# Deeper vector product ring, rebalanced Pool and gather schedule, paced first-chunk loads, and d_part folded into x3 in the CIN tower

A Trainium2 kernel in raw Bass, reviewed for correctness before it was run.

## The reference

~~~python
import numpy as np
import jax
import jax.numpy as jnp
def _softmax(x, axis=-1):
    return jax.nn.softmax(x, axis=axis)
def _gelu(x):
    return jax.nn.gelu(x, approximate=True)
def _silu(x):
    return jax.nn.silu(x)
def _sigmoid(x):
    return jax.nn.sigmoid(x)
def _layernorm(x, axis=-1, eps=1e-05):
    m = jnp.mean(x, axis=axis, keepdims=True)
    v = jnp.var(x, axis=axis, keepdims=True)
    return (x - m) / jnp.sqrt(v + eps)
def _scatter_add(tgt, idx, src, axis=0):
    return tgt.at[idx].add(src)
def _segment_sum(src, seg, n):
    return jax.ops.segment_sum(src, seg, n)
kernel_name = 'mk_dlrm_tower_d1_rec_r8_2dd2ba'
def setup_inputs(seed: int=0):
    np.random.seed(seed)
    _w = jnp.asarray
    def _rec_inputs():
        import jax
        import jax.numpy as jnp
        _tk = jax.random.key(seed)
        dense_ctx = jax.random.normal(jax.random.fold_in(_tk, 190), (512, 16), jnp.float32)
        ids = jnp.stack([jax.random.randint(jax.random.fold_in(_tk, 200 + f), (512,), 0, v, jnp.int32) for f, v in enumerate([1000, 1250, 125000, 1000, 1000, 1000, 1000, 125000, 1000, 12500, 12500, 12500, 1000, 1000, 1250, 125000, 1250, 1250, 1000, 12500, 125000, 12500, 1250, 125000, 125000, 125000, 1000, 1000, 1250, 1000, 1000, 1250])], axis=1)
        tbl_0 = 0.05 * jax.random.normal(jax.random.fold_in(_tk, 500 + 0), (1000, 16), jnp.float32)
        tbl_1 = 0.05 * jax.random.normal(jax.random.fold_in(_tk, 500 + 1), (1250, 16), jnp.float32)
        tbl_2 = 0.05 * jax.random.normal(jax.random.fold_in(_tk, 500 + 2), (125000, 16), jnp.float32)
        tbl_3 = 0.05 * jax.random.normal(jax.random.fold_in(_tk, 500 + 3), (1000, 16), jnp.float32)
        tbl_4 = 0.05 * jax.random.normal(jax.random.fold_in(_tk, 500 + 4), (1000, 16), jnp.float32)
        tbl_5 = 0.05 * jax.random.normal(jax.random.fold_in(_tk, 500 + 5), (1000, 16), jnp.float32)
        tbl_6 = 0.05 * jax.random.normal(jax.random.fold_in(_tk, 500 + 6), (1000, 16), jnp.float32)
        tbl_7 = 0.05 * jax.random.normal(jax.random.fold_in(_tk, 500 + 7), (125000, 16), jnp.float32)
        tbl_8 = 0.05 * jax.random.normal(jax.random.fold_in(_tk, 500 + 8), (1000, 16), jnp.float32)
        tbl_9 = 0.05 * jax.random.normal(jax.random.fold_in(_tk, 500 + 9), (12500, 16), jnp.float32)
        tbl_10 = 0.05 * jax.random.normal(jax.random.fold_in(_tk, 500 + 10), (12500, 16), jnp.float32)
        tbl_11 = 0.05 * jax.random.normal(jax.random.fold_in(_tk, 500 + 11), (12500, 16), jnp.float32)
        tbl_12 = 0.05 * jax.random.normal(jax.random.fold_in(_tk, 500 + 12), (1000, 16), jnp.float32)
        tbl_13 = 0.05 * jax.random.normal(jax.random.fold_in(_tk, 500 + 13), (1000, 16), jnp.float32)
        tbl_14 = 0.05 * jax.random.normal(jax.random.fold_in(_tk, 500 + 14), (1250, 16), jnp.float32)
        tbl_15 = 0.05 * jax.random.normal(jax.random.fold_in(_tk, 500 + 15), (125000, 16), jnp.float32)
        tbl_16 = 0.05 * jax.random.normal(jax.random.fold_in(_tk, 500 + 16), (1250, 16), jnp.float32)
        tbl_17 = 0.05 * jax.random.normal(jax.random.fold_in(_tk, 500 + 17), (1250, 16), jnp.float32)
        tbl_18 = 0.05 * jax.random.normal(jax.random.fold_in(_tk, 500 + 18), (1000, 16), jnp.float32)
        tbl_19 = 0.05 * jax.random.normal(jax.random.fold_in(_tk, 500 + 19), (12500, 16), jnp.float32)
        tbl_20 = 0.05 * jax.random.normal(jax.random.fold_in(_tk, 500 + 20), (125000, 16), jnp.float32)
        tbl_21 = 0.05 * jax.random.normal(jax.random.fold_in(_tk, 500 + 21), (12500, 16), jnp.float32)
        tbl_22 = 0.05 * jax.random.normal(jax.random.fold_in(_tk, 500 + 22), (1250, 16), jnp.float32)
        tbl_23 = 0.05 * jax.random.normal(jax.random.fold_in(_tk, 500 + 23), (125000, 16), jnp.float32)
        tbl_24 = 0.05 * jax.random.normal(jax.random.fold_in(_tk, 500 + 24), (125000, 16), jnp.float32)
        tbl_25 = 0.05 * jax.random.normal(jax.random.fold_in(_tk, 500 + 25), (125000, 16), jnp.float32)
        tbl_26 = 0.05 * jax.random.normal(jax.random.fold_in(_tk, 500 + 26), (1000, 16), jnp.float32)
        tbl_27 = 0.05 * jax.random.normal(jax.random.fold_in(_tk, 500 + 27), (1000, 16), jnp.float32)
        tbl_28 = 0.05 * jax.random.normal(jax.random.fold_in(_tk, 500 + 28), (1250, 16), jnp.float32)
        tbl_29 = 0.05 * jax.random.normal(jax.random.fold_in(_tk, 500 + 29), (1000, 16), jnp.float32)
        tbl_30 = 0.05 * jax.random.normal(jax.random.fold_in(_tk, 500 + 30), (1000, 16), jnp.float32)
        tbl_31 = 0.05 * jax.random.normal(jax.random.fold_in(_tk, 500 + 31), (1250, 16), jnp.float32)
        _rk = jax.random.fold_in(_tk, 7)
        W_top1 = 0.0693375 * jax.random.normal(jax.random.fold_in(_tk, 801), (208, 512), jnp.float32)
        W_top2 = 0.0441942 * jax.random.normal(jax.random.fold_in(_tk, 802), (512, 256), jnp.float32)
        W_top3 = 0.0625 * jax.random.normal(jax.random.fold_in(_tk, 803), (256, 1), jnp.float32)
        b_top1 = jnp.zeros((512,), jnp.float32)
        b_top2 = jnp.zeros((256,), jnp.float32)
        return (dense_ctx, ids, tbl_0, tbl_1, tbl_2, tbl_3, tbl_4, tbl_5, tbl_6, tbl_7, tbl_8, tbl_9, tbl_10, tbl_11, tbl_12, tbl_13, tbl_14, tbl_15, tbl_16, tbl_17, tbl_18, tbl_19, tbl_20, tbl_21, tbl_22, tbl_23, tbl_24, tbl_25, tbl_26, tbl_27, tbl_28, tbl_29, tbl_30, tbl_31, W_top1, b_top1, W_top2, b_top2, W_top3)
    dense_ctx, ids, tbl_0, tbl_1, tbl_2, tbl_3, tbl_4, tbl_5, tbl_6, tbl_7, tbl_8, tbl_9, tbl_10, tbl_11, tbl_12, tbl_13, tbl_14, tbl_15, tbl_16, tbl_17, tbl_18, tbl_19, tbl_20, tbl_21, tbl_22, tbl_23, tbl_24, tbl_25, tbl_26, tbl_27, tbl_28, tbl_29, tbl_30, tbl_31, W_top1, b_top1, W_top2, b_top2, W_top3 = _rec_inputs()
    def _L0_rec_setup():
        import jax, jax.numpy as jnp
        import numpy as np
        B, M, D = (2048, 32, 16)
        LAYERS = [64, 64, 64]
        key = jax.random.key(seed)
        ks = jax.random.split(key, 4)
        inp = {'embeddings': jax.random.normal(ks[0], (B, M, D), dtype=jnp.float32)}
        hk_1 = M
        for i, hk in enumerate(LAYERS):
            scale = (2.0 / (M * hk_1 + hk)) ** 0.5
            inp[f'W{i}'] = jax.random.normal(ks[i + 1], (M, hk_1, hk), dtype=jnp.float32) * scale
            hk_1 = hk
        return inp
    _L0_rec_all = _L0_rec_setup()
    _L0_rec_in = {k: v for k, v in _L0_rec_all.items() if k in ('W0', 'W1', 'W2')}
    del _L0_rec_all
    return {'dense_ctx': dense_ctx, 'ids': ids, 'tbl_0': tbl_0, 'tbl_1': tbl_1, 'tbl_2': tbl_2, 'tbl_3': tbl_3, 'tbl_4': tbl_4, 'tbl_5': tbl_5, 'tbl_6': tbl_6, 'tbl_7': tbl_7, 'tbl_8': tbl_8, 'tbl_9': tbl_9, 'tbl_10': tbl_10, 'tbl_11': tbl_11, 'tbl_12': tbl_12, 'tbl_13': tbl_13, 'tbl_14': tbl_14, 'tbl_15': tbl_15, 'tbl_16': tbl_16, 'tbl_17': tbl_17, 'tbl_18': tbl_18, 'tbl_19': tbl_19, 'tbl_20': tbl_20, 'tbl_21': tbl_21, 'tbl_22': tbl_22, 'tbl_23': tbl_23, 'tbl_24': tbl_24, 'tbl_25': tbl_25, 'tbl_26': tbl_26, 'tbl_27': tbl_27, 'tbl_28': tbl_28, 'tbl_29': tbl_29, 'tbl_30': tbl_30, 'tbl_31': tbl_31, 'W_top1': W_top1, 'b_top1': b_top1, 'W_top2': W_top2, 'b_top2': b_top2, 'W_top3': W_top3, 'L0_rec_W0': _L0_rec_in['W0'], 'L0_rec_W1': _L0_rec_in['W1'], 'L0_rec_W2': _L0_rec_in['W2']}
def reference(dense_ctx, ids, tbl_0, tbl_1, tbl_2, tbl_3, tbl_4, tbl_5, tbl_6, tbl_7, tbl_8, tbl_9, tbl_10, tbl_11, tbl_12, tbl_13, tbl_14, tbl_15, tbl_16, tbl_17, tbl_18, tbl_19, tbl_20, tbl_21, tbl_22, tbl_23, tbl_24, tbl_25, tbl_26, tbl_27, tbl_28, tbl_29, tbl_30, tbl_31, W_top1, b_top1, W_top2, b_top2, W_top3, L0_rec_W0, L0_rec_W1, L0_rec_W2):
    import jax
    import jax.numpy as jnp
    def _L0_rec_ref(embeddings, W0, W1, W2):
        import jax, jax.numpy as jnp
        import numpy as np
        B, M, D = (2048, 32, 16)
        LAYERS = [64, 64, 64]
        x0 = embeddings
        xk = x0
        outs = []
        for W in (W0, W1, W2):
            xk = jax.nn.relu(jnp.einsum('bmd,bhd,mhk->bkd', x0, xk, W))
            outs.append(jnp.sum(xk, axis=2))
        return jnp.concatenate(outs, axis=1)
    e = jnp.stack([tbl_0[ids[:, 0]], tbl_1[ids[:, 1]], tbl_2[ids[:, 2]], tbl_3[ids[:, 3]], tbl_4[ids[:, 4]], tbl_5[ids[:, 5]], tbl_6[ids[:, 6]], tbl_7[ids[:, 7]], tbl_8[ids[:, 8]], tbl_9[ids[:, 9]], tbl_10[ids[:, 10]], tbl_11[ids[:, 11]], tbl_12[ids[:, 12]], tbl_13[ids[:, 13]], tbl_14[ids[:, 14]], tbl_15[ids[:, 15]], tbl_16[ids[:, 16]], tbl_17[ids[:, 17]], tbl_18[ids[:, 18]], tbl_19[ids[:, 19]], tbl_20[ids[:, 20]], tbl_21[ids[:, 21]], tbl_22[ids[:, 22]], tbl_23[ids[:, 23]], tbl_24[ids[:, 24]], tbl_25[ids[:, 25]], tbl_26[ids[:, 26]], tbl_27[ids[:, 27]], tbl_28[ids[:, 28]], tbl_29[ids[:, 29]], tbl_30[ids[:, 30]], tbl_31[ids[:, 31]]], axis=1)
    z = _L0_rec_ref(e, L0_rec_W0, L0_rec_W1, L0_rec_W2)
    z = z.reshape(z.shape[0], -1)
    h = jnp.concatenate([z, dense_ctx], axis=1)
    h = jnp.maximum(h @ W_top1 + b_top1, 0.0)
    h = jnp.maximum(h @ W_top2 + b_top2, 0.0)
    y = h @ W_top3
    return y
_drawn_inputs = setup_inputs
def setup_inputs(seed=0):
    import zlib
    import numpy as np
    out = dict(_drawn_inputs(seed))
    spreads = {'b_top1': (0.0, 2.0), 'b_top2': (0.0, 0.8)}
    factors = {'tbl_0': 8.0,
     'tbl_1': 8.0,
     'tbl_2': 8.0,
     'tbl_3': 8.0,
     'tbl_4': 8.0,
     'tbl_5': 8.0,
     'tbl_6': 8.0,
     'tbl_7': 8.0,
     'tbl_8': 8.0,
     'tbl_9': 8.0,
     'tbl_10': 8.0,
     'tbl_11': 8.0,
     'tbl_12': 8.0,
     'tbl_13': 8.0,
     'tbl_14': 8.0,
     'tbl_15': 8.0,
     'tbl_16': 8.0,
     'tbl_17': 8.0,
     'tbl_18': 8.0,
     'tbl_19': 8.0,
     'tbl_20': 8.0,
     'tbl_21': 8.0,
     'tbl_22': 8.0,
     'tbl_23': 8.0,
     'tbl_24': 8.0,
     'tbl_25': 8.0,
     'tbl_26': 8.0,
     'tbl_27': 8.0,
     'tbl_28': 8.0,
     'tbl_29': 8.0,
     'tbl_30': 8.0,
     'tbl_31': 8.0,
     'L0_rec_W0': 3.468,
     'L0_rec_W1': 8.0,
     'L0_rec_W2': 8.0,
     'dense_ctx': 7.331}
    for name, (base, spread) in spreads.items():
        noise = np.random.default_rng([zlib.crc32(name.encode()), seed]).standard_normal(out[name].shape)
        drawn = base * np.exp(spread * noise) if base else spread * noise
        out[name] = jnp.asarray(drawn.astype(out[name].dtype))
    for name, factor in factors.items():
        out[name] = (out[name] * factor).astype(out[name].dtype)
    return out
~~~

## The kernel before

This version passed the check below.

~~~python
from contextlib import ExitStack
import concourse.bass as bass
from concourse import mybir
B, M, D, K = 512, 32, 16, 64
P = 128
NCH = B // P
GRP = 512
PAIR = 2 * GRP
COLS = P * D
NT0 = M // 2 // 4 + 1
NQ = NT0 - 1
NT = M * K // P
TG = 2
NG = NT // TG
H1, H2 = 512, 256
RING_V = 4
RING_G = 2
RING_A = 2
class Plan:
    def __init__(self, phases, pool_tiles, gathers, l0_pair1, split, turn, spread, l0_pair0, sums):
        self.phases, self.pool_tiles = phases, pool_tiles
        self.gathers = gathers
        self.l0_pair1 = l0_pair1
        self.split, self.turn, self.spread = split, turn, spread
        self.l0_pair0 = l0_pair0
        self.sums = sums
        self.vector, self.pool = {}, {}
        v = g = 0
        for ph in phases:
            for t in range(NT):
                self.vector[ph, t], self.pool[ph, t] = v, g
                if self.by_pool(ph, t):
                    g += 1
                else:
                    v += 1
        self.vector_total, self.pool_total = v, g
    def by_pool(self, ph, t):
        return t in self.pool_tiles[ph]
    def vector_after(self, ph, t):
        return self.vector[ph, t] + (not self.by_pool(ph, t))
    def pool_after(self, ph, t):
        return self.pool[ph, t] + self.by_pool(ph, t)
WARM = 34
EARLY = 28
GATHERS_BEFORE = (5, 7)
BODY = Plan(phases=[(1, 0), (1, 1), (2, 0), (2, 1)],
            pool_tiles={(1, 0): (7, 13), (1, 1): (3, 7, 11, 14), (2, 0): (3, 7, 11, 14), (2, 1): (5, 11)},
            gathers={(1, 0): (7, 6), (1, 1): (4, 3, 0, 0), (2, 0): (0, 0, 0, 0)},
            l0_pair1=[((1, 0), t) for t in (0, 2, 4, 6, 8, 10)],
            split=[((1, 1), 11), ((1, 1), 14)], turn=((2, 0), 3), spread=[((2, 0), 9), ((2, 0), 11)],
            l0_pair0=[((2, 1), t) for t in (0, 2, 4, 6, 8, 10)],
            sums={((1, 0), 5): (0, 0), ((1, 1), 3): (0, 1), ((1, 1), 7): (1, 0), ((2, 0), 6): (1, 1),
                  ((2, 1), 6): (2, 0)})
FIRST = Plan(phases=[(1, 0), (2, 0), (1, 1), (2, 1)],
             pool_tiles={(1, 0): (13,), (2, 0): (4, 8, 11, 14), (1, 1): (2, 5, 8, 11, 14), (2, 1): (5, 11)},
             gathers={(1, 0): (20,), (2, 0): (0, 0, 0, 0), (1, 1): (0, 0, 0, 0, 0)},
             l0_pair1=[((1, 0), 7), ((1, 0), 9), ((1, 0), 11), ((1, 0), 13), ((2, 0), 0), ((2, 0), 0)],
             split=[((2, 0), 3), ((2, 0), 5)], turn=((2, 0), 8), spread=[((2, 0), 11), ((2, 0), 13)],
             l0_pair0=[((1, 1), 9), ((1, 1), 11), ((1, 1), 13), ((1, 1), 15), ((2, 1), 0), ((2, 1), 0)],
             sums={((1, 0), 5): (0, 0), ((2, 0), 6): (1, 0), ((2, 0), 9): (0, 1), ((1, 1), 6): (2, 0),
                   ((2, 1), 4): (1, 1)})
LAST = Plan(phases=BODY.phases,
            pool_tiles={(1, 0): (2, 5, 8, 11, 14), (1, 1): (2, 5, 8, 11, 14), (2, 0): (2, 5, 8, 11, 14),
                        (2, 1): (3, 6, 9, 12, 14)},
            gathers=None, l0_pair1=BODY.l0_pair1, split=[], turn=None, spread=[], l0_pair0=[], sums=BODY.sums)
SUM_BEFORE = ((1, 0), 3)
VN, GN = BODY.vector_total, BODY.pool_total
AN = 2 * NT0
assert VN % RING_V == 0 and GN % RING_G == 0 and AN % RING_A == 0
assert (FIRST.vector_total, FIRST.pool_total) == (VN, GN)
assert FIRST.phases[3] == BODY.phases[3] and FIRST.pool_tiles[2, 1] == BODY.pool_tiles[2, 1]
assert sum(sum(g) for g in FIRST.gathers.values()) == sum(sum(g) for g in BODY.gathers.values()) \
    == M - sum(GATHERS_BEFORE)
def cin_tower(nc, ids, tables, spread, w0, w0_t, w0_diag, w0_mh, w0_hm, w1, w2, w_top1, b_top1,
              w_top2, b_top2, w_top3, dense_t, out):
    f32, bf16, i32 = mybir.dt.float32, mybir.dt.bfloat16, mybir.dt.int32
    ALU, ACT, AX = mybir.AluOpType, mybir.ActivationFunctionType, mybir.AxisListType
    ctx = ExitStack()
    with ctx:
        def sb(name, shape, dt=f32):
            return ctx.enter_context(nc.sbuf_tensor(name, shape, dt))
        def ps(name, shape, dt=f32):
            return ctx.enter_context(nc.psum_tensor(name, shape, dt))
        def sem(name):
            return ctx.enter_context(nc.semaphore(name))
        x0_dram = nc.dram_tensor("x0_dram", (NCH, 2, M, PAIR), f32, kind="Internal").ap()
        x0b = sb("x0b", [P, 2, NT, PAIR])
        w1_sb = sb("w1_sb", [P, NT, K])
        w2_sb = sb("w2_sb", [P, NT, K])
        w0_sb = sb("w0_sb", [P, NT0, K])
        spread_sb = sb("spread_sb", [P, NT0 + 1, P], bf16)
        ids_all = sb("ids_all", [P, NCH, M], i32)
        ids_sb = sb("ids_sb", [P, M], i32)
        rows = sb("rows", [P, M, D])
        parts = sb("parts", [P, D, 4, M], bf16)
        parts_t = sb("parts_t", [P, COLS], bf16)
        x0_rows = sb("x0_rows", [2 * M, PAIR])
        x_pool = sb("x_pool", [P, 2, PAIR])
        z_v = sb("z_v", [P, RING_V, PAIR])
        z_g = sb("z_g", [P, RING_G, PAIR])
        z_a = sb("z_a", [P, RING_A, PAIR])
        x3 = sb("x3", [P, PAIR])
        features = sb("features", [P, 2, B])
        d_part = sb("d_part", [P, P])
        wt1_b = sb("wt1_b", [P, H1])
        b1_sb = sb("b1_sb", [P, H1 // P])
        b2_sb = sb("b2_sb", [P, H2 // P])
        early = x0b[:, 1, :, :].rearrange("p t c -> p (t c)")
        w0_all = early[0:M, 0:M * K]
        w0_all_t = early[0:M, M * K:2 * M * K]
        w0_sum = early[0:M, 2 * M * K:2 * M * K + K]
        w0_twice = early[0:M, 2 * M * K + K:2 * M * K + 2 * K]
        w0_add = early[:, 2 * M * K + 2 * K:2 * M * K + 2 * K + (NT0 - 1) * K].rearrange("p (t k) -> p t k", k=K)
        late = x0b[:, 0, :, :].rearrange("p t c -> p (t c)")
        wt1_a = late[:, 0:H1]
        wt2 = late[:, 3072:4096].rearrange("p (t n) -> p t n", n=H2)
        wt3 = late[:, 4096:4098]
        h1 = late[:, 5120:5120 + H1 // P * B].rearrange("p (t c) -> p t c", c=B)
        h2 = late[:, 7168:7168 + H2 // P * B].rearrange("p (t c) -> p t c", c=B)
        y_sb = late[:, 8192:8192 + P]
        acc = ps("acc", [P, 2, GRP])
        x_ps = ps("x_ps", [P, 2, PAIR])
        q_ps = ps("q_ps", [P, PAIR])
        turned = q_ps[:, :].bitcast(bf16)
        ids_in, ids_ready = sem("ids_in"), sem("ids_ready")
        consts_in, w0_in, w1_in, w2_in, top_in = (sem(n) for n in ("consts_in", "w0_in", "w1_in", "w2_in", "top_in"))
        zero_done, w0_step, w0_ready = sem("zero_done"), sem("w0_step"), sem("w0_ready")
        gathered = sem("gathered")
        part0_done, rest1_done, part1_done = sem("part0_done"), sem("rest1_done"), sem("part1_done")
        split_done = sem("split_done")
        turn_done, parts_t_done = sem("turn_done"), sem("parts_t_done")
        spread_done, x0_rows_done = sem("spread_done"), sem("x0_rows_done")
        x0_stored = [sem(f"x0_stored_{p}") for p in range(2)]
        x0b_in = [[sem(f"x0b_in_{p}_{g}") for g in range(NG)] for p in range(2)]
        q_ready = sem("q_ready")
        z_v_made, z_g_made, z_a_made = sem("z_v_made"), sem("z_g_made"), sem("z_a_made")
        z_v_free, z_g_free, z_a_free = sem("z_v_free"), sem("z_g_free"), sem("z_a_free")
        x_ps_done = [sem(f"x_ps_done_{p}") for p in range(2)]
        acts_out = [sem(f"acts_out_{p}") for p in range(2)]
        acts_free = [sem(f"acts_free_{p}") for p in range(2)]
        gathered_early = sem("gathered_early")
        top_b_in, part2_early = sem("top_b_in"), sem("part2_early")
        parts_t_first = sem("parts_t_first")
        x_ps_half = sem("x_ps_half")
        d_part_done = sem("d_part_done")
        mlp_mm, mlp_act, y_done, y_out = sem("mlp_mm"), sem("mlp_act"), sem("y_done"), sem("y_out")
        sp_step, pool_step = sem("sp_step"), sem("pool_step")
        def q_buffer(pair, j):
            return q_ps[:, :] if j % 2 == 1 else x_ps[:, pair, :]
        def layer0_z(n, first):
            return z_v[:, n % RING_V, :] if first else z_a[:, n % RING_A, :]
        def all_gathered(c):
            return 16 * M * (c + 1) - 16 * EARLY
        def steps_at(hooks, ph, t):
            for at, step in hooks:
                if at == (ph, t):
                    step()
        block = ctx.enter_context(nc.Block())
        @block.sync
        def _(sp):
            def x0_round_trip(c, first):
                def store(p):
                    sp.wait_ge(x0_rows_done, 2 * c + p + 1)
                    sp.sem_inc(sp_step, 1)
                    sp.dma_start(x0_dram[c, p], x0_rows[M * p:M * p + M, :]).then_inc(x0_stored[p], 16)
                store(0)
                if not first:
                    store(1)
                for p in range(2):
                    sp.wait_ge(x0_stored[p], 16 * (c + 1))
                    sp.sem_inc(sp_step, 1)
                    if first and p == 1:
                        sp.wait_ge(w0_ready, 1)
                    for g in range(NG):
                        if first and (p, g) == (0, 2):
                            store(1)
                        if not first:
                            t = TG * g + TG - 1
                            sp.wait_ge(z_v_made, (c - 1) * VN + BODY.vector_after((2, p), t))
                            sp.sem_inc(sp_step, 1)
                            sp.wait_ge(z_g_made, (c - 1) * GN + BODY.pool_after((2, p), t))
                            sp.sem_inc(sp_step, 1)
                        for t in range(TG * g, TG * (g + 1)):
                            src = x0_dram[c, p, 2 * t:2 * t + 2, :]
                            src = src.rearrange("m (o n) -> m o n", o=1).to_broadcast([2, K, PAIR])
                            sp.dma_start(x0b[:, p, t, :], src).then_inc(x0b_in[p][g], 16)
            sp.dma_start(ids_all[:, :, :], ids.rearrange("(c p) f -> p c f", p=P)).then_inc(ids_in, 16)
            x0_round_trip(0, True)
            with sp.Fori(0, NCH - 1) as c:
                x0_round_trip(c + 1, False)
            sp.wait_ge(z_v_made, (NCH - 1) * VN + LAST.vector_after((2, 0), NT - 1))
            sp.wait_ge(z_g_made, (NCH - 1) * GN + LAST.pool_after((2, 0), NT - 1))
            sp.dma_start(wt1_a, w_top1[0:P, :]).then_inc(top_in, 16)
            sp.dma_start(wt2, w_top2.rearrange("(t p) n -> p t n", p=P)).then_inc(top_in, 16)
            sp.dma_start(wt3, w_top3).then_inc(top_in, 16)
            sp.wait_ge(y_done, 1)
            sp.dma_start(out.rearrange("(c b) o -> c (o b)", b=P), y_sb[0:P:P // NCH, :]).then_inc(y_out, 16)
            sp.wait_ge(y_out, 16)
        @block.gpsimd
        def _(pool):
            def start_gathers(c):
                if isinstance(c, int) and c == 0:
                    pool.wait_ge(ids_in, 16)
                    pool.tensor_copy(ids_sb[:, :], ids_all[:, 0, :]).then_inc(ids_ready, 1)
                    pool.wait_ge(ids_ready, 1)
                    return
                pool.wait_ge(gathered, all_gathered(c - 1))
                pool.tensor_copy(ids_sb[:, :], ids_all[:, bass.ds(c, 1), :].rearrange("p c f -> p (c f)"))\
                    .then_inc(ids_ready, 1)
                pool.wait_ge(ids_ready, c + 1)
                pool.sem_inc(pool_step, 1)
                pool.wait_ge(split_done, c)
                pool.sem_inc(pool_step, 1)
            def gather(f, done=gathered):
                pool.indirect_dma_start(rows[:, f, :], None, tables[f],
                                        bass.IndirectOffsetOnAxis(ids_sb[:, f:f + 1], 0)).then_inc(done, 16)
            def phase(ph, c, count, field, gathers=None):
                layer, p = ph
                for n, t in enumerate(count.pool_tiles[ph]):
                    for _ in range(gathers[n] if gathers else 0):
                        gather(field)
                        field += 1
                    if n == 0:
                        pool.wait_ge(acts_out[p], 3 * c + layer + p)
                    pool.wait_ge(x0b_in[p][t // TG], 16 * TG * (c + 1))
                    k = count.pool[ph, t]
                    pool.wait_ge(z_g_free, c * GN + k + 1)
                    pool.tensor_tensor(z_g[:, k % RING_G, :], x_pool[:, p, :], x0b[:, p, t, :],
                                       ALU.mult).then_inc(z_g_made, 1)
                return field
            def from_layer1(c, count, field):
                for ph in count.phases[:3]:
                    field = phase(ph, c, count, field, count.gathers and count.gathers[ph])
            start_gathers(0)
            for f in range(M):
                gather(f, gathered_early if f < EARLY else gathered)
            start_gathers(1)
            for f in range(sum(GATHERS_BEFORE)):
                gather(f)
            from_layer1(0, FIRST, sum(GATHERS_BEFORE))
            with pool.Fori(1, NCH - 1) as c:
                start_gathers(c + 1)
                field = phase((2, 1), c - 1, BODY, 0, GATHERS_BEFORE)
                from_layer1(c, BODY, field)
            phase((2, 1), NCH - 2, BODY, 0)
            from_layer1(NCH - 1, LAST, 0)
            phase((2, 1), NCH - 1, LAST, 0)
        @block.scalar
        def _(act):
            act.dma_start(spread_sb[:, :, :], spread.rearrange("t k p -> k t p")).then_inc(consts_in, 16)
            act.dma_start(w0_sb[:, 0:NT0 - 1, :], w0_mh.rearrange("(t p) k -> p t k", p=P)).then_inc(w0_in, 16)
            act.dma_start(w0_add, w0_hm.rearrange("(t p) k -> p t k", p=P)).then_inc(w0_in, 16)
            act.dma_start(w0_all, w0.rearrange("m h k -> m (h k)")).then_inc(w0_in, 16)
            act.dma_start(w0_all_t, w0_t.rearrange("m h k -> m (h k)")).then_inc(w0_in, 16)
            act.dma_start(w0_twice, w0_diag).then_inc(w0_in, 16)
            act.dma_start(w1_sb[:, :, :], w1.rearrange("(t p) k -> p t k", p=P)).then_inc(w1_in, 16)
            act.dma_start(w2_sb[:, :, :], w2.rearrange("(t p) k -> p t k", p=P)).then_inc(w2_in, 16)
            act.wait_ge(zero_done, 4)
            act.dma_start(wt1_b[0:K + D, :], w_top1[P:3 * K + D, :]).then_inc(top_b_in, 16)
            act.dma_start(features[K:K + D, 1, :], dense_t).then_inc(top_b_in, 16)
            act.dma_start(b1_sb[:, :], b_top1).then_inc(consts_in, 16)
            act.dma_start(b2_sb[:, :], b_top2).then_inc(consts_in, 16)
            def part0(lo=0, hi=M):
                act.activation(parts[:, :, 0, lo:hi].rearrange("p d m -> p m d"), rows[:, lo:hi, :],
                               ACT.Copy).then_inc(part0_done, 1)
            def part1(lo=0, hi=M):
                act.activation(parts[:, :, 1, lo:hi].rearrange("p d m -> p m d"), rows[:, lo:hi, :],
                               ACT.Copy).then_inc(part1_done, 1)
            def turn(c, p):
                act.wait_ge(turn_done, 2 * c + p + 1)
                act.activation(parts_t[:, p * PAIR:(p + 1) * PAIR], turned[:, p * PAIR:(p + 1) * PAIR],
                               ACT.Copy).then_inc(parts_t_done, 1)
            def save_x0(c, p):
                act.wait_ge(spread_done, 2 * c + p + 1)
                act.activation(x0_rows[M * p:M * p + M, :], q_ps[0:M, :], ACT.Copy).then_inc(x0_rows_done, 1)
            def squares(c, p):
                first = isinstance(c, int) and (c, p) == (0, 0)
                for t in range(NT0):
                    n = p * NT0 + t
                    if not first:
                        act.wait_ge(z_a_free, c * AN + n + 1)
                    elif t >= RING_V:
                        act.wait_ge(z_a_free, RING_A + t - RING_V + 1)
                    if t < NQ:
                        act.wait_ge(q_ready, (c * 2 + p) * NQ + t + 1)
                        act.activation(layer0_z(n, first), q_buffer(p, t), ACT.Square).then_inc(z_a_made, 1)
                    else:
                        act.wait_ge(x0_rows_done, 2 * c + p + 1)
                        act.activation(layer0_z(n, first)[0:M, :], x0_rows[M * p:M * p + M, :],
                                       ACT.Square).then_inc(z_a_made, 1)
            def evict(layer, p, c, count=None):
                if layer == 0:
                    act.wait_ge(z_a_free, RING_A + c * AN + (p + 1) * NT0)
                else:
                    act.wait_ge(z_v_free, RING_V + c * VN + count.vector_after((layer, p), NT - 1))
                def relu(dst, half, groups=(0, 1)):
                    for grp in groups:
                        last = act.activation(dst[half * K:(half + 1) * K, grp * GRP:(grp + 1) * GRP],
                                              acc[grp * K:(grp + 1) * K, p, :], ACT.Relu)
                    return last
                if isinstance(c, int) and (c, layer, p) == (0, 0, 0):
                    relu(x_ps[:, p, :], 0, [0])
                    relu(x_ps[:, p, :], 1, [0]).then_inc(x_ps_done[p], 1)
                    act.wait_ge(x_ps_half, 1)
                elif layer < 2:
                    relu(x_ps[:, p, :], 0)
                    relu(x_ps[:, p, :], 1).then_inc(x_ps_done[p], 1)
                act.wait_ge(acts_free[p], 3 * c + layer + 1)
                if layer < 2:
                    relu(x_pool[:, p, :], 0)
                    relu(x_pool[:, p, :], 1).then_inc(acts_out[p], 1)
                else:
                    relu(x3, p).then_inc(acts_out[p], 1)
            act.sem_inc(acts_out[1], 1)
            act.wait_ge(gathered_early, 16 * EARLY)
            part0(0, EARLY)
            act.wait_ge(rest1_done, 1)
            part1(0, EARLY)
            act.wait_ge(gathered, all_gathered(0))
            part0(EARLY, M)
            act.wait_ge(rest1_done, 2)
            part1(EARLY, M)
            turn(0, 0)
            squares(0, 0)
            evict(0, 0, 0)
            def next_split(c):
                act.wait_ge(gathered, all_gathered(c + 1))
                part0()
                act.wait_ge(rest1_done, c + 3)
                part1()
            def next_x0(c):
                turn(c + 1, 0)
                turn(c + 1, 1)
                save_x0(c + 1, 0)
                save_x0(c + 1, 1)
            squares(0, 1)
            evict(1, 0, 0, FIRST)
            evict(0, 1, 0)
            next_split(0)
            act.wait_ge(x0_stored[1], 16)
            next_x0(0)
            evict(2, 0, 0, FIRST)
            squares(1, 0)
            evict(1, 1, 0, FIRST)
            evict(0, 0, 1)
            evict(2, 1, 0, FIRST)
            def chunk(c, count, last):
                squares(c, 1)
                evict(0, 1, c)
                evict(1, 0, c, count)
                if not last:
                    next_split(c)
                evict(1, 1, c, count)
                if not last:
                    next_x0(c)
                evict(2, 0, c, count)
                if not last:
                    squares(c + 1, 0)
                    evict(0, 0, c + 1)
                evict(2, 1, c, count)
            with act.Fori(1, NCH - 1) as c:
                chunk(c, BODY, False)
            chunk(NCH - 1, LAST, True)
            act.wait_ge(consts_in, 48)
            for n in range(H1 // P):
                act.wait_ge(mlp_mm, n + 1)
                act.activation(h1[:, n, :], x_ps[:, n // 2, (n % 2) * GRP:(n % 2 + 1) * GRP], ACT.Relu,
                               bias=b1_sb[:, n:n + 1]).then_inc(mlp_act, 1)
            for n in range(H2 // P):
                act.wait_ge(mlp_mm, H1 // P + n + 1)
                act.activation(h2[:, n, :], q_ps[:, n * GRP:(n + 1) * GRP], ACT.Relu,
                               bias=b2_sb[:, n:n + 1]).then_inc(mlp_act, 1)
            act.wait_ge(mlp_mm, (H1 + H2) // P + 1)
            act.activation(y_sb, acc[:, 0, 0:P], ACT.Copy).then_inc(y_done, 1)
        @block.vector
        def _(dve):
            dve.memset(parts[:, :, 3, :], 0.0).then_inc(zero_done, 1)
            dve.memset(w0_sb[:, NQ, :], 0.0).then_inc(zero_done, 1)
            dve.memset(wt1_b[K:P, :], 0.0).then_inc(zero_done, 1)
            dve.memset(features[K:P, 1, :], 0.0).then_inc(zero_done, 1)
            for p in range(2):
                dve.sem_inc(acts_free[p], 1)
            dve.wait_ge(w0_in, 80)
            w0_pairs = w0_sb[:, 0:NT0 - 1, :]
            dve.tensor_tensor(w0_pairs, w0_pairs, w0_add, ALU.add).then_inc(w0_step, 1)
            dve.tensor_tensor(w0_all, w0_all, w0_all_t, ALU.add).then_inc(w0_step, 1)
            dve.wait_ge(w0_step, 2)
            dve.tensor_scalar(w0_pairs, w0_pairs, 0.5, None, ALU.mult).then_inc(w0_step, 1)
            dve.tensor_reduce(w0_sum, w0_all.rearrange("m (h k) -> m k h", k=K), AX.X, ALU.add).then_inc(w0_step, 1)
            dve.tensor_scalar(w0_twice, w0_twice, 2.0, None, ALU.mult).then_inc(w0_step, 1)
            dve.wait_ge(w0_step, 5)
            twice = w0_sb[P - M:P, NT0 - 2, :]
            dve.tensor_scalar(twice, twice, 0.5, None, ALU.mult).then_inc(w0_step, 1)
            dve.wait_ge(zero_done, 2)
            dve.scalar_tensor_tensor(w0_sb[0:M, NT0 - 1, :], w0_sum, -0.5, w0_twice, ALU.mult,
                                     ALU.add).then_inc(w0_step, 1)
            dve.wait_ge(w0_step, 7)
            dve.sem_inc(w0_ready, 1)
            def split1(n, lo=0, hi=M):
                dve.wait_ge(part0_done, n)
                dve.tensor_tensor(rows[:, lo:hi, :], rows[:, lo:hi, :],
                                  parts[:, :, 0, lo:hi].rearrange("p d m -> p m d"),
                                  ALU.subtract).then_inc(rest1_done, 1)
            def split2(n, lo=0, hi=M):
                dve.wait_ge(part1_done, n)
                return dve.tensor_tensor(parts[:, :, 2, lo:hi].rearrange("p d m -> p m d"), rows[:, lo:hi, :],
                                         parts[:, :, 1, lo:hi].rearrange("p d m -> p m d"), ALU.subtract)
            def sums(layer, p, c):
                n = 3 * c + layer
                dve.wait_ge(acts_out[p], n + 1 + p)
                half = slice(K, P) if layer == 1 else slice(0, K)
                src = x3[p * K:(p + 1) * K, :] if layer == 2 else x_pool[half, p, :]
                src = src.rearrange("p (d b) -> p b d", b=P)
                dst = features[half, layer // 2, bass.ds(c * P, P)]
                if p == 0:
                    dve.tensor_reduce(dst, src, AX.X, ALU.add).then_inc(acts_free[p], 1)
                    return
                if not (isinstance(n, int) and n == 0):
                    dve.wait_ge(d_part_done, n)
                dve.tensor_reduce(d_part[half, :], src, AX.X, ALU.add).then_inc(acts_free[p], 1)
                dve.wait_ge(acts_free[p], n + 2)
                dve.tensor_tensor(dst, dst, d_part[half, :], ALU.add).then_inc(d_part_done, 1)
            def chunk(c, count, first, last):
                hooks = [(at, lambda lp=lp: sums(*lp, c)) for at, lp in count.sums.items()]
                if not first:
                    hooks.append((SUM_BEFORE, lambda: sums(2, 1, c - 1)))
                if not last:
                    hooks += [(count.split[0], lambda: split1(c + 3)),
                              (count.split[1], lambda: split2(c + 3).then_inc(split_done, 1))]
                for ph in count.phases:
                    layer, p = ph
                    for t in range(NT):
                        steps_at(hooks, ph, t)
                        if count.by_pool(ph, t):
                            continue
                        k = count.vector[ph, t]
                        if t == 0:
                            dve.wait_ge(x_ps_done[p], 2 * c + layer)
                        if count.vector[ph, TG * (t // TG)] == k:
                            dve.wait_ge(x0b_in[p][t // TG], 16 * TG * (c + 1))
                        dve.wait_ge(z_v_free, c * VN + k + 1)
                        dve.tensor_tensor(z_v[:, k % RING_V, :], x_ps[:, p, :], x0b[:, p, t, :],
                                          ALU.mult).then_inc(z_v_made, 1)
            split1(1, 0, EARLY)
            split2(1, 0, EARLY).then_inc(part2_early, 1)
            split1(2, EARLY, M)
            split2(2, EARLY, M).then_inc(split_done, 1)
            dve.wait_ge(turn_done, 2)
            dve.tensor_copy(parts_t[:, PAIR:COLS], turned[:, PAIR:COLS]).then_inc(parts_t_first, 1)
            for p in range(2):
                dve.wait_ge(spread_done, p + 1)
                dve.tensor_copy(x0_rows[M * p:M * p + M, :], x_ps[0:M, 1, :]).then_inc(x0_rows_done, 1)
            dve.wait_ge(z_a_free, RING_A + NT0)
            for half in range(2):
                last = dve.tensor_scalar(x_ps[half * K:(half + 1) * K, 0, GRP:PAIR], acc[K:P, 0, :], 0.0, None,
                                         ALU.max)
            last.then_inc(x_ps_half, 1)
            dve.wait_ge(x_ps_half, 1)
            chunk(0, FIRST, True, False)
            with dve.Fori(1, NCH - 1) as c:
                chunk(c, BODY, False, False)
            chunk(NCH - 1, LAST, False, True)
            sums(2, 1, NCH - 1)
        @block.tensor
        def _(pe):
            pe.wait_ge(consts_in, 48)
            pe.wait_ge(zero_done, 2)
            ident = spread_sb[:, NT0, :]
            pe.sem_inc(z_v_free, RING_V)
            pe.sem_inc(z_g_free, RING_G)
            pe.sem_inc(z_a_free, RING_A)
            def turn_parts(c):
                pe.wait_ge(split_done, c + 1)
                for p in range(2):
                    for d in range(p * D // 2, (p + 1) * D // 2):
                        last = pe.transpose(turned[:, d * P:(d + 1) * P],
                                            parts[:, d, :, :].rearrange("p k m -> p (k m)"), ident)
                    last.then_inc(turn_done, 1)
            def spread_to(dst, j, p):
                for n in range(2):
                    cols = slice(p * PAIR + n * GRP, p * PAIR + (n + 1) * GRP)
                    last = pe.matmul(dst[:, n * GRP:(n + 1) * GRP], spread_sb[:, j, :], parts_t[:, cols],
                                     start=True, stop=True)
                return last
            def spread_x0(c, p):
                if p == 0:
                    pe.wait_ge(parts_t_done, 2 * c + 1)
                else:
                    pe.wait_ge(x0_rows_done, 2 * c + 1)
                spread_to(q_ps[:, :], NQ, p).then_inc(spread_done, 1)
            def multiply(w, z, p, start, stop):
                for grp in range(2):
                    last = pe.matmul(acc[grp * K:(grp + 1) * K, p, :], w, z[:, grp * GRP:(grp + 1) * GRP],
                                     start=start, stop=stop)
                return last
            def layer0_steps(c, p):
                def first():
                    if p == 0:
                        pe.wait_ge(x0_rows_done, 2 * (c + 1))
                    else:
                        pe.wait_ge(z_a_made, c * AN + NT0)
                    for j in range(2):
                        spread_to(q_buffer(p, j), j, p).then_inc(q_ready, 1)
                    pe.wait_ge(acts_out[p], 3 * c + 1 if p else 3 * c)
                in_first = isinstance(c, int) and (c, p) == (0, 0)
                def tile(t):
                    n = p * NT0 + t
                    pe.wait_ge(z_a_made, c * AN + n + 1)
                    if t + 2 < NQ:
                        spread_to(q_buffer(p, t + 2), t + 2, p).then_inc(q_ready, 1)
                    multiply(w0_sb[:, t, :], layer0_z(n, in_first), p, t == 0, t == NT0 - 1).then_inc(z_a_free, 1)
                return [first] + [lambda t=t: tile(t) for t in range(NT0)]
            def chunk(c, count, last):
                hooks = list(zip(count.l0_pair1, layer0_steps(c, 1)))
                if not last:
                    hooks += [(count.turn, lambda: turn_parts(c + 1)), (count.spread[0], lambda: spread_x0(c + 1, 0)),
                              (count.spread[1], lambda: spread_x0(c + 1, 1))]
                    hooks += zip(count.l0_pair0, layer0_steps(c + 1, 0))
                for ph in count.phases:
                    layer, p = ph
                    w = (w1_sb, w2_sb)[layer - 1]
                    for t in range(NT):
                        steps_at(hooks, ph, t)
                        if t == 0:
                            pe.wait_ge(acts_out[p], 3 * c + layer + p)
                        if count.by_pool(ph, t):
                            k = count.pool[ph, t]
                            pe.wait_ge(z_g_made, c * GN + k + 1)
                            z, used = z_g[:, k % RING_G, :], z_g_free
                        else:
                            k = count.vector[ph, t]
                            pe.wait_ge(z_v_made, c * VN + k + 1)
                            z, used = z_v[:, k % RING_V, :], z_v_free
                        multiply(w[:, t, :], z, p, t == 0, t == NT - 1).then_inc(used, 1)
            pe.wait_ge(gathered_early, 16 * EARLY)
            for _ in range(WARM):
                pe.matmul(acc[:, 0, 0:P], ident, ident, start=True, stop=True)
            turn_parts(0)
            pe.wait_ge(parts_t_done, 1)
            spread_to(q_buffer(0, 0), 0, 0).then_inc(q_ready, 1)
            spread_to(x_ps[:, 1, :], NQ, 0).then_inc(spread_done, 1)
            pe.wait_ge(parts_t_first, 1)
            spread_to(q_buffer(0, 1), 1, 0).then_inc(q_ready, 1)
            pe.wait_ge(w0_ready, 1)
            for t, step in enumerate(layer0_steps(0, 0)[1:]):
                step()
                if t == 1:
                    pe.wait_ge(x0_rows_done, 1)
                    spread_to(x_ps[:, 1, :], NQ, 1).then_inc(spread_done, 1)
            pe.wait_ge(x0_rows_done, 2)
            pe.wait_ge(w1_in, 16)
            pe.wait_ge(w2_in, 16)
            chunk(0, FIRST, False)
            with pe.Fori(1, NCH - 1) as c:
                chunk(c, BODY, False)
            chunk(NCH - 1, LAST, True)
            def hidden1(n):
                return x_ps[:, n // 2, (n % 2) * GRP:(n % 2 + 1) * GRP]
            pe.wait_ge(top_in, 48)
            pe.wait_ge(top_b_in, 32)
            pe.wait_ge(d_part_done, 3 * NCH - 1)
            for n in range(H1 // P):
                pe.matmul(hidden1(n), wt1_a[:, n * P:(n + 1) * P], features[:, 0, :], start=True, stop=False)
            for done, cols in ((3 * NCH - 3, slice(0, B - P)), (3 * NCH, slice(B - P, B))):
                pe.wait_ge(d_part_done, done)
                for n in range(H1 // P):
                    last = pe.matmul(hidden1(n)[:, cols], wt1_b[:, n * P:(n + 1) * P], features[:, 1, cols],
                                     start=False, stop=cols.stop == B)
                    if cols.stop == B:
                        last.then_inc(mlp_mm, 1)
            for t in range(H1 // P):
                pe.wait_ge(mlp_act, t + 1)
                for n in range(H2 // P):
                    last = pe.matmul(q_ps[:, n * GRP:(n + 1) * GRP], wt2[:, t, n * P:(n + 1) * P], h1[:, t, :],
                                     start=(t == 0), stop=(t == H1 // P - 1))
                    if t == H1 // P - 1:
                        last.then_inc(mlp_mm, 1)
            pe.wait_ge(acts_out[0], 3 * NCH)
            for t in range(H2 // P):
                pe.wait_ge(mlp_act, H1 // P + t + 1)
                for c in range(NCH):
                    last = pe.matmul(acc[c * P // NCH:c * P // NCH + 1, 0, 0:P], wt3[:, t:t + 1],
                                     h2[:, t, c * P:(c + 1) * P], start=(t == 0), stop=(t == H2 // P - 1))
            last.then_inc(mlp_mm, 1)
def kernel(**inputs):
    import ml_dtypes
    import numpy as np
    import concourse.bacc as bacc
    from concourse.bass_utils import run_bass_kernel_spmd
    nc = bacc.Bacc("TRN2", target_bir_lowering=False, num_devices=1)
    arrays = {}
    def give(name, a):
        a = np.ascontiguousarray(a)
        arrays[name] = a
        return nc.dram_tensor(name, a.shape, mybir.dt.from_np(a.dtype), kind="ExternalInput").ap()
    row = np.arange(M * M // 2)
    m, h = row % M, (row % M + row // M + 1) % M
    part_field = np.arange(P)[:, None] % M
    spread = [(part_field == m[i:i + P]) + 1 * (part_field == h[i:i + P]) for i in range(0, len(row), P)]
    spread += [part_field == np.arange(P) % M, np.eye(P)]
    spread = np.stack(spread).astype(ml_dtypes.bfloat16)
    w0 = np.asarray(inputs["L0_rec_W0"])
    args = [
        give("ids", np.asarray(inputs["ids"])),
        [give(f"tbl_{f}", np.asarray(inputs[f"tbl_{f}"])) for f in range(M)],
        give("spread", spread),
        give("w0", w0),
        give("w0_t", w0.transpose(1, 0, 2)),
        give("w0_diag", w0[np.arange(M), np.arange(M)]),
        give("w0_mh", w0[m, h]),
        give("w0_hm", w0[h, m]),
        give("w1", np.asarray(inputs["L0_rec_W1"]).reshape(M * K, K)),
        give("w2", np.asarray(inputs["L0_rec_W2"]).reshape(M * K, K)),
        give("w_top1", np.asarray(inputs["W_top1"])),
        give("b_top1", np.asarray(inputs["b_top1"]).reshape(-1, P).T),
        give("w_top2", np.asarray(inputs["W_top2"])),
        give("b_top2", np.asarray(inputs["b_top2"]).reshape(-1, P).T),
        give("w_top3", np.asarray(inputs["W_top3"]).reshape(-1, P).T),
        give("dense_t", np.asarray(inputs["dense_ctx"]).T),
        nc.dram_tensor("y", (B, 1), mybir.dt.float32, kind="ExternalOutput").ap(),
    ]
    cin_tower(nc, *args)
    got = run_bass_kernel_spmd(nc, [arrays], core_ids=[0])
    return got.results[0]["y"]
~~~

## The change

The change gives the Vector engine a fifth product buffer so that it can run further ahead of TensorE. It moves two more tiles per chunk to GpSimd in `FIRST` and `BODY`, and shifts gathers and hooks to match. The first chunk's broadcast loads are paced to two groups in flight, so that early groups land sooner. The SBUF for the fifth buffer is partly recovered by placing `d_part` in the first 128 columns of `x3`.

~~~diff
--- before.py
+++ after.py
@@ -11,10 +11,11 @@
 NQ = NT0 - 1
 NT = M * K // P
 TG = 2
 NG = NT // TG
+AHEAD = 2
 H1, H2 = 512, 256
-RING_V = 4
+RING_V = 5
 RING_G = 2
 RING_A = 2
 class Plan:
     def __init__(self, phases, pool_tiles, gathers, l0_pair1, split, turn, spread, l0_pair0, sums):
@@ -41,22 +42,22 @@
     def pool_after(self, ph, t):
         return self.pool[ph, t] + self.by_pool(ph, t)
 WARM = 34
 EARLY = 28
-GATHERS_BEFORE = (5, 7)
+GATHERS_BEFORE = (6, 9)
 BODY = Plan(phases=[(1, 0), (1, 1), (2, 0), (2, 1)],
-            pool_tiles={(1, 0): (7, 13), (1, 1): (3, 7, 11, 14), (2, 0): (3, 7, 11, 14), (2, 1): (5, 11)},
-            gathers={(1, 0): (7, 6), (1, 1): (4, 3, 0, 0), (2, 0): (0, 0, 0, 0)},
+            pool_tiles={(1, 0): (7, 13), (1, 1): (2, 5, 8, 11, 14), (2, 0): (2, 5, 8, 11, 14), (2, 1): (5, 11)},
+            gathers={(1, 0): (9, 8), (1, 1): (0, 0, 0, 0, 0), (2, 0): (0, 0, 0, 0, 0)},
             l0_pair1=[((1, 0), t) for t in (0, 2, 4, 6, 8, 10)],
             split=[((1, 1), 11), ((1, 1), 14)], turn=((2, 0), 3), spread=[((2, 0), 9), ((2, 0), 11)],
             l0_pair0=[((2, 1), t) for t in (0, 2, 4, 6, 8, 10)],
             sums={((1, 0), 5): (0, 0), ((1, 1), 3): (0, 1), ((1, 1), 7): (1, 0), ((2, 0), 6): (1, 1),
                   ((2, 1), 6): (2, 0)})
 FIRST = Plan(phases=[(1, 0), (2, 0), (1, 1), (2, 1)],
-             pool_tiles={(1, 0): (13,), (2, 0): (4, 8, 11, 14), (1, 1): (2, 5, 8, 11, 14), (2, 1): (5, 11)},
-             gathers={(1, 0): (20,), (2, 0): (0, 0, 0, 0), (1, 1): (0, 0, 0, 0, 0)},
-             l0_pair1=[((1, 0), 7), ((1, 0), 9), ((1, 0), 11), ((1, 0), 13), ((2, 0), 0), ((2, 0), 0)],
-             split=[((2, 0), 3), ((2, 0), 5)], turn=((2, 0), 8), spread=[((2, 0), 11), ((2, 0), 13)],
+             pool_tiles={(1, 0): (8, 14), (2, 0): (3, 6, 9, 11, 14), (1, 1): (2, 5, 8, 11, 14), (2, 1): (5, 11)},
+             gathers={(1, 0): (9, 8), (2, 0): (0, 0, 0, 0, 0), (1, 1): (0, 0, 0, 0, 0)},
+             l0_pair1=[((1, 0), 2), ((1, 0), 4), ((1, 0), 6), ((1, 0), 8), ((2, 0), 0), ((2, 0), 0)],
+             split=[((2, 0), 6), ((2, 0), 8)], turn=((2, 0), 10), spread=[((2, 0), 12), ((2, 0), 14)],
              l0_pair0=[((1, 1), 9), ((1, 1), 11), ((1, 1), 13), ((1, 1), 15), ((2, 1), 0), ((2, 1), 0)],
              sums={((1, 0), 5): (0, 0), ((2, 0), 6): (1, 0), ((2, 0), 9): (0, 1), ((1, 1), 6): (2, 0),
                    ((2, 1), 4): (1, 1)})
 LAST = Plan(phases=BODY.phases,
@@ -100,12 +101,12 @@
         z_g = sb("z_g", [P, RING_G, PAIR])
         z_a = sb("z_a", [P, RING_A, PAIR])
         x3 = sb("x3", [P, PAIR])
         features = sb("features", [P, 2, B])
-        d_part = sb("d_part", [P, P])
         wt1_b = sb("wt1_b", [P, H1])
         b1_sb = sb("b1_sb", [P, H1 // P])
         b2_sb = sb("b2_sb", [P, H2 // P])
+        d_part = x3[:, 0:P]
         early = x0b[:, 1, :, :].rearrange("p t c -> p (t c)")
         w0_all = early[0:M, 0:M * K]
         w0_all_t = early[0:M, M * K:2 * M * K]
         w0_sum = early[0:M, 2 * M * K:2 * M * K + K]
@@ -173,8 +174,10 @@
                         sp.wait_ge(w0_ready, 1)
                     for g in range(NG):
                         if first and (p, g) == (0, 2):
                             store(1)
+                        if first and p * NG + g >= AHEAD:
+                            sp.wait_ge(x0b_in[(p * NG + g - AHEAD) // NG][(g - AHEAD) % NG], 16 * TG)
                         if not first:
                             t = TG * g + TG - 1
                             sp.wait_ge(z_v_made, (c - 1) * VN + BODY.vector_after((2, p), t))
                             sp.sem_inc(sp_step, 1)
~~~

## The check

The check is the build for the chip, then a run in the instruction-level simulator with its race detector on. The run must end, and the outputs must be finite and agree with the reference within bounds. The ways it can end:

A. it passes
B. a data race: two accesses to the same memory (SBUF, PSUM or DRAM) that nothing orders, a PSUM bank conflict among them
C. a semaphore race: a wait that different increments can meet, or an increment or clear that is not ordered with a wait and can change what the wait sees
D. deadlock or hang: instructions wait on each other for ever, whether the build finds the cycle, the simulator stops, or the run times out
E. NaN or inf turns up in an output or on the way
F. wrong values: finite, but they differ from the reference by more than the check allows
G. a read of memory that was never written or still holds another tile's data, or an access out of bounds
H. the build refuses the kernel: no space, an operand or instruction that the hardware rules do not allow, or a check of the builder such as low-precision accumulation
I. the chip stops the program with an error

## The review, before the run

**Plan counts, safe.** BODY gives Pool 2+5+5+2 = 14 tiles, so VN = 50 and GN = 14. 50 % 5, 14 % 2 and 10 % 2 are all 0. FIRST also gives 50 and 14. Gathers are 15 before plus 17 in the phases, 32 in both plans. BODY's and FIRST's (2,1) both start at Pool index 12, so the shared loop body stays valid.

**Refill of x0b after FIRST, safe.** `sp` uses BODY counts although FIRST runs (2,0) second. BODY's first threshold for (2,0) is 27 vector and 7 Pool products. FIRST finishes (2,0) at 25 and 7, so the tiles are free.

**AHEAD waits, safe.** Group index 8 (p=1, g=0) maps to `x0b_in[0][6]`, and index 10 maps to `x0b_in[1][0]`. Each semaphore receives exactly two DMAs of 16 in this round, so 32 means both landed. `store(1)` is issued before the first such wait, and each such wait is for loads that `sp` has already issued, so no cycle forms.

**d_part inside x3, safe.**
- `evict(2,0,c)` overwrites partitions 0–63. In FIRST, `acts_free[0]` can reach 3 at (2,0),6, before `sums(0,1)` at (2,0),9.
- The eviction also waits on `z_v_free` through tile 15 of (2,0), and DVE makes that tile after the sum.
- `evict(2,1,c)` is ordered after `sums(1,1,c)` in the same way.
- `sums(2,1,c)` reads partitions 64–127 and writes 0–63, after `sums(2,0,c)`. The existing `d_part_done` waits order the rest.

**Moved hooks, safe.** In FIRST, `layer0_steps(0, 1)` now begins at (1,0),2. It reuses `x_ps[:, 1, :]` after `x0_rows_done` = 2 and `q_ps` after `z_a_made` = 5. It accumulates in `acc[:, 1, :]` while the phase uses `acc[:, 0, :]`. The split, turn and spread hooks at 6, 8, 10, 12 and 14 keep their producer order, and ACT reaches `next_split(0)` after steps PE has already passed.

**SBUF space, tight.** The tensors sum to about 212,376 bytes per partition. The Trainium skill's SBUF page leaves roughly 208 KiB (212,992) after the descriptor scratch. It appears to fit with a few hundred bytes left.

**Ring size in the first layer 0, least trusted.** `RING_V` also selects buffers in `layer0_z`: `z_v[:, n % RING_V, :] if first else z_a[:, n % RING_A, :]`. For chunk 0, pair 0, n runs 0 to 4.

Tiles 0–3 write all 128 partitions. Tile 4 is the remainder and writes only 32: `act.activation(layer0_z(n, first)[0:M, :], x0_rows[M * p:M * p + M, :], ACT.Square)`.

PE still reads the whole slot, through `multiply(w0_sb[:, t, :], layer0_z(n, in_first), ...)` and `z[:, grp * GRP:(grp + 1) * GRP]`. Weight rows 32–127 of `w0_sb[:, NQ, :]` are zeroed by memset, so the design needs the other 96 rows only to be finite.

With `RING_V = 4`, tile 4 went to slot 0. Tile 0's squares had filled that slot, so the stale rows were finite. With 5, tile 4 goes to slot 4, and nothing has written partitions 32–127 there.

The DVE's first `z_v` write comes only after `dve.wait_ge(z_a_free, RING_A + NT0)`, which is after this matmul. No memset covers `z_v`. The simulator holds NaN in those bytes, and zero times NaN is NaN in the contraction.

Every column of both halves of `acc[:, 0, :]` therefore becomes NaN in the last layer-0 step. The ReLU evictions would carry it into `x_ps`, `x_pool` and on to the output. No semaphore is involved, so the race detector has nothing to report here.

Later chunks are safe: `z_a` slots 0 and 1 have both been fully written before a remainder tile lands in them.

The remaining doubt is the form of the report. The cause is a read of never-written SBUF. Since such memory is filled with NaN rather than refused, the first visible sign should be the non-finite value.

Chances: A 3%, B 3%, C 1%, D 2%, E 52%, F 2%, G 32%, H 4%, I 1%.

Forecast: E

## The result

The version read memory that it had not written, or went out of bounds.

~~~text
RuntimeError: Attempt to read data for sbuf tensor z_v (id: 18) accessed memory that's partially uninitialized
~~~

## The repair

A later version passed the same check. Against the failing version:

~~~diff
--- before.py
+++ after.py
@@ -149,7 +149,7 @@
         def q_buffer(pair, j):
             return q_ps[:, :] if j % 2 == 1 else x_ps[:, pair, :]
         def layer0_z(n, first):
-            return z_v[:, n % RING_V, :] if first else z_a[:, n % RING_A, :]
+            return z_v[:, n % NQ, :] if first else z_a[:, n % RING_A, :]
         def all_gathered(c):
             return 16 * M * (c + 1) - 16 * EARLY
         def steps_at(hooks, ph, t):
@@ -282,8 +282,8 @@
                     n = p * NT0 + t
                     if not first:
                         act.wait_ge(z_a_free, c * AN + n + 1)
-                    elif t >= RING_V:
-                        act.wait_ge(z_a_free, RING_A + t - RING_V + 1)
+                    elif t == NQ:
+                        act.wait_ge(z_a_free, RING_A + 1)
                     if t < NQ:
                         act.wait_ge(q_ready, (c * 2 + p) * NQ + t + 1)
                         act.activation(layer0_z(n, first), q_buffer(p, t), ACT.Square).then_inc(z_a_made, 1)
~~~

## Which parts matter

Each of these was run through the same check:

- only the part of the repair at lines 152 to 152 (from `return z_v[:, n % RING_V, :] if first else z_a[:, n % RING_A, :]`) of the failing version: passed the check
- only the part of the repair at lines 285 to 286 (from `elif t >= RING_V:`) of the failing version: read memory that it had not written, or went out of bounds, as before

## Why

**The fault.** The change sets `RING_V = 5`. That constant also chooses the buffers of the first layer-0 pass: `return z_v[:, n % RING_V, :] if first else z_a[:, n % RING_A, :]`.

`NT0 = M // 2 // 4 + 1` is 5 and `NQ` is 4. In `squares(0, 0)`, n = t runs from 0 to 4. Tiles 0 to 3 square whole spread products into slots 0 to 3, on all 128 partitions.

Tile 4 is the remainder. It writes only 32 partitions: `act.activation(layer0_z(n, first)[0:M, :], x0_rows[M * p:M * p + M, :], ...`. PE reads the same slot on all 128 partitions through `z[:, grp * GRP:(grp + 1) * GRP]` in `multiply`.

The design relies on rows 32 to 127 holding some finite value, because `dve.memset(w0_sb[:, NQ, :], 0.0)` zeroes the matching weight rows. With `RING_V = 4`, 4 % 4 = 0, so the remainder landed on tile 0's squares and the other 96 rows were written. With 5, 4 % 5 = 4, a slot that nothing has written.

No `memset` covers `z_v`. The DVE's first product comes only after `dve.wait_ge(z_a_free, RING_A + NT0)`, that is 7: two counts from the start of the PE program and five from layer 0's multiplies. The remainder's multiply is the fifth.

PE's read of slot 4 therefore finds 32 of 128 partitions written. That fits the message: `sbuf tensor z_v (id: 18) accessed memory that's partially uninitialized`.

**The repair.** The line at 152, `z_v[:, n % NQ, :]`, is the cure. It puts the remainder back in slot 0 whatever the ring depth. It passed when run alone. It restores the condition the zero weights need, so it does not merely silence the check.

The lines at 285 to 286 do not remove this fault. Run alone they failed as before, because the remainder still went to slot 4. They restore the old wait: with `RING_V = 4`, `RING_A + t - RING_V + 1` at t = 4 was 3, and `RING_A + 1` is 3. With 5, `elif t >= RING_V:` can never hold, since t stops at 4.

That wait guards the reuse of slot 0. The line at 152 passed without it because another path gives the same order. At t = 3, ACT waits for `q_ready` to reach 4. The fourth increment comes from `spread_to(q_buffer(p, t + 2), t + 2, p)` in `tile(1)`, which PE issues after the multiply of tile 0. The Trainium skill's TensorE page says matmuls start and end in program order, so tile 0's squares have been read by then. The restored wait states that order openly.

The new Plan tables, the `AHEAD` waits and `d_part` inside `x3` are left alone by the repair, and the version with only the line at 152 passed with them in place.

**Not settled.** The message names the tensor, not the instruction. The code and the runs of parts point to the remainder's multiply.

## On a chip

It may do harm, depending on what the SBUF bytes of slot 4 hold when the kernel starts. The code multiplies them by zero weights, so finite leftovers add nothing, while a NaN or infinity pattern would put NaN into `acc[:, 0, :]`. This rests on the code; nothing shown tells what a chip leaves in unwritten SBUF, and no chip run is shown.

## The review in hindsight

The review named the cause in full: tile 4 writes 32 partitions, `n % RING_V` sends it to slot 4, and PE reads all 128. The letter went wrong at "Since such memory is filled with NaN rather than refused, the first visible sign should be the non-finite value."

That step assumed the simulator would let the read through and report only what came out of it. The NaN fill was known; that a read of unwritten bytes is never reported in its own right was not established.

The review itself described the cause as "a read of never-written SBUF", which is case G in the list of endings. By the code, the read in `multiply` comes before any NaN can reach `acc`, so case G was the earlier event. It received 32% against 52% for E.

The rest of the trace holds up: the counts of 50 and 14, and the order of DVE's first `z_v` write after layer 0. One thing was left out. With `RING_V = 5` the branch `elif t >= RING_V:` goes dead, because t never passes 4; that line stands just above the calls of `layer0_z` in `squares` and shows that tile 4 no longer reuses a written slot.

## What to carry to other kernels

When a ring's depth changes, find every use of the constant, including indices and waits that borrow the ring for another purpose, and work out each slot with the new number. A partial write followed by a matmul's full-width read is safe only if an earlier write to the same tensor covers the rest. Zero weights make finite stale rows harmless, but they do not make unwritten rows readable in the simulator. Check as well whether a guard written against the constant can still become true.
